# A change to a kernel

A Trainium2 kernel in raw Bass. Each change is traced through the code before it is run; then its result is given, and at the end why.

## The inputs

From the reference program:

~~~python
kernel_name = 'mk_gnn_preln_d4_gnn_r32_cd4fd2'
~~~

The reference program's inputs, by name, type and shape:

~~~text
x: float32 [3125, 64]
src: int32 [53125]
dst: int32 [53125]
edge_attr_64: float32 [53125, 64]
edge_weight: float32 [53125]
L1_gnn_W: float32 [64, 64]
L1_gnn_b: float32 [64]
L2_gnn_W_self: float32 [64, 64]
L2_gnn_W_neigh: float32 [64, 64]
L3_gnn_msg_W1: float32 [192, 128]
L3_gnn_msg_b1: float32 [128]
L3_gnn_msg_W2: float32 [128, 64]
L3_gnn_msg_b2: float32 [64]
L3_gnn_node_W1: float32 [128, 128]
L3_gnn_node_b1: float32 [128]
L3_gnn_node_W2: float32 [128, 64]
L3_gnn_node_b2: float32 [64]
L3_gnn_ln_scale: float32 [64]
L3_gnn_ln_offset: float32 [64]
~~~

## The kernel

This version passes the check below. Parts that the changes do not touch are left out, as marked.

~~~python
from contextlib import ExitStack
import concourse.bass as bass
from concourse import mybir
F32 = mybir.dt.float32
F16 = mybir.dt.float16
BF16 = mybir.dt.bfloat16
I32 = mybir.dt.int32
ALU = mybir.AluOpType
ACT = mybir.ActivationFunctionType
AX = mybir.AxisListType
N = 3125
E = 53125
D = 64
HID = 128
P = 128
NC = -(-N // P)
NPAD = NC * P
LASTN = N - (NC - 1) * P
T = -(-E // P)
FULL = E // P
TAIL = E - FULL * P
G = 4
Q = 4
IT = T // (G * Q)
ROUNDS = -(-NC // 4)
LAST_GROUP = T // G - 1
LAST_EDGES = E - LAST_GROUP * G * P
EPS = 1e-5
W = 128
assert T == G * Q * IT
# ... lines 31 to 36 left out
LASTB = NB - (NC - 1) * BC
KC, KG = 20, 5
LOW = 2048.0
NOWHERE = 4000
GW = 64
GROUPS = T // G
OUT_COLS = (slice(0, 12), slice(12, NC))
THR = 208
GP = 125
PASS_DEG, PASS_L0, PASS_L1, PASS_L2, PASS_L3 = 0, 1, 4, 5, 6
NPASS = 7
def general_path(nc, sem, base_row, x, src, dst, edge_attr, edge_weight, w1, b1, w2s, w2n, mw1, mb1, mw2, mb2,
                 nw1, nb1, nw2, nb2, ln_scale, ln_offset, out):
    with ExitStack() as ctx:
        def sb(name, shape, dt=F32):
            return ctx.enter_context(nc.sbuf_tensor(name, shape, dt))
        table = nc.dram_tensor("general_table", [N, D], F32, kind="Internal").ap()
        pr_table = nc.dram_tensor("general_pr_table", [N + W, HID], F32, kind="Internal").ap()
        drel_flat = nc.dram_tensor("general_drel_flat", [T * P], F32, kind="Internal").ap()
        raw_dst = sb("general_raw_dst", [P, 4, P], I32)
        raw_src = sb("general_raw_src", [P, 4, P], I32)
# ... lines 58 to 61 left out
        src_i = sb("general_src_i", [P, 4 * P], I32)
        wcol = sb("general_wcol", [P, 4 * P])
        ident = sb("general_ident", [P, P])
        iota_i = sb("general_iota_i", [P, P], I32)
        iota_row = sb("general_iota_row", [P, P])
        iota_ip = sb("general_iota_ip", [P, 1], I32)
# ... lines 68 to 70 left out
        w1_sb = sb("general_w1_sb", [D, D])
# ... lines 72 to 75 left out
        mw1_se = sb("general_mw1_se", [P, HID])
        mw1_r = sb("general_mw1_r", [D, HID])
        mb1_sb = sb("general_mb1_sb", [HID, 1])
        mw2_sb = sb("general_mw2_sb", [HID, D])
        mb2_row = sb("general_mb2_row", [1, G, D])
        nw1_h = sb("general_nw1_h", [D, HID])
        nw1_a = sb("general_nw1_a", [D, HID])
        nb1_sb = sb("general_nb1_sb", [HID, 1])
        nw2_sb = sb("general_nw2_sb", [HID, D])
        b1_bc = sb("general_b1_bc", [P, D])
# ... lines 86 to 88 left out
        xs = sb("general_xs", [GP, NC, D])
        hs = sb("general_hs", [GP, NC, D])
# ... lines 91 to 101 left out
        h_t = sb("general_h_t", [D, NC, GP])
        acc_t = sb("general_acc_t", [D, N + W])
# ... lines 104 to 116 left out
        big = ctx.enter_context(nc.psum_tensor("general_big", [P, 4, 512], F32))
        seg = ctx.enter_context(nc.psum_tensor("general_seg", [P, 4, 512], F32))
        big_nodes = big[:, :, :].rearrange("p a b -> p (a b)")[0:GP, 0:NC * D].rearrange("p (c d) -> p c d", d=D)
        ld_edges, ld_x, ld_w = sem("ld_edges"), sem("ld_x"), sem("ld_w")
        fills = sem("fills")
        pads = sem("pads")
# ... lines 123 to 145 left out
        ev = sem
        def on_sync(sp):
            sp.dma_start(xs[:, :, :], x.rearrange("(p c) d -> p c d", c=NC)).then_inc(ld_x, 16)
            sp.wait_ge(pads, 3)
            for raw, flat in ((raw_dst, dst), (raw_src, src), (raw_w, edge_weight)):
                sp.dma_start(raw[:, 0:3, :], flat[0:3 * P * P].rearrange("(c p e) -> p c e", p=P, e=P)).then_inc(ld_edges, 16)
                sp.dma_start(raw[0:FULL - 3 * P, 3, :], flat[3 * P * P:FULL * P].rearrange("(p e) -> p e", e=P)).then_inc(ld_edges, 16)
                sp.dma_start(raw[FULL - 3 * P:T - 3 * P, 3, 0:TAIL], flat[FULL * P:E].rearrange("(p e) -> p e", p=1)).then_inc(ld_edges, 16)
# ... lines 154 to 161 left out
            for a, b in loads:
                sp.dma_start(a, b).then_inc(ld_w, 16)
            sp.wait_ge(ev("drel_t_ready"), 1)
            sp.dma_start(drel_flat[0:3 * P * P].rearrange("(c p e) -> p c e", p=P, e=P), drel_t[:, 0:3, :]).then_inc(drel_stored, 16)
            sp.dma_start(drel_flat[3 * P * P:T * P].rearrange("(p e) -> p e", e=P), drel_t[0:T - 3 * P, 3, :]).then_inc(drel_stored, 16)
            sp.wait_ge(fills, 7)
            sp.dma_start(pr_table[N:N + W, :], ident[:, :]).then_inc(ev("pr_stored"), 16)
# ... lines 169 to 175 left out
            def l3_loads(it, q, base, edges):
                sp.wait_ge(seg_done[q], 1 + PASS_L3 * IT + it)
                if edges == G * P:
                    sp.dma_start(X[:, q, :, D:2 * D],
                                 edge_attr[bass.ds(base * P, G * P), :].rearrange("(j e) d -> e j d", e=P)).then_inc(edges_loaded[q], 16)
                else:
                    whole = edges // P
                    sp.dma_start(X[:, q, 0:whole, D:2 * D],
                                 edge_attr[base * P:(base + whole) * P, :].rearrange("(j e) d -> e j d", e=P)).then_inc(tail_loaded, 16)
                    sp.wait_ge(tail_loaded, 16)
                    sp.dma_start(X[0:edges - whole * P, q, whole, D:2 * D],
                                 edge_attr[(base + whole) * P:E, :]).then_inc(edges_loaded[q], 16)
                sp.dma_start(drel_bc[:, q, :], drel_flat[bass.ds(base * P, G * P)].partition_broadcast(P)).then_inc(drel_loaded[q], 16)
# ... lines 189 to 191 left out
                for j in range(G):
                    sp.dma_start(prw[:, q, j, :], pr_table[bass.ds(nodes[j], W), :]).then_inc(prw_loaded[q], 16)
# ... lines 194 to 199 left out
            sp.dma_start(out.rearrange("(p c) d -> p c d", c=NC), xs[:, :, :]).then_inc(ev("out_stored"), 16)
            sp.wait_ge(ev("out_stored"), 16)
        def on_gpsimd(pool):
            pool.memset(raw_dst[:, 3, :], 1000000).then_inc(pads, 1)
            pool.memset(raw_src[:, 3, :], 0).then_inc(pads, 1)
            pool.memset(raw_w[:, 3, :], 0.0).then_inc(pads, 1)
            pool.memset(ident[:, :], 0.0).then_inc(pool_chain, 1)
            pool.iota(iota_i[:, :], [[1, P]], base=0, channel_multiplier=0).then_inc(pool_chain, 1)
            pool.iota(iota_ip[:, :], [[1, 1]], base=0, channel_multiplier=1).then_inc(pool_chain, 1)
            pool.wait_ge(pool_chain, 3)
            pool.affine_select(out=ident[:, :], in_=ident[:, :], compare_op=ALU.not_equal, fill=1.0,
                               base=0, pattern=[[-1, P]], channel_multiplier=1).then_inc(fills, 1)
            pool.tensor_copy(iota_row[:, :], iota_i[:, :]).then_inc(fills, 1)
            pool.tensor_copy(iota_p[:, :], iota_ip[:, :]).then_inc(fills, 1)
            pool.memset(ones_row[:, :], 1.0).then_inc(fills, 1)
            pool.memset(neg_half[:, :], -0.5).then_inc(fills, 1)
            pool.memset(ow[:, :, :, :], 1.0).then_inc(fills, 1)
            pool.memset(X[:, :, :, :], 0.0).then_inc(fills, 1)
            def powers(k):
                pool.wait_ge(rstd_in, k)
                pool.tensor_tensor(st_b[:, :], st_a[:, :], neg_half[0:GP, :], ALU.pow).then_inc(rstd_out, 1)
            def gathers(g):
                pool.wait_ge(table_stored, 16 * (g + 1))
                with pool.Fori(0, IT) as it:
                    for q in range(Q):
                        pool.wait_ge(idx_ready[q], g * IT + it + 1)
                        pool.wait_ge(seg_done[q], 1 + (g + 1) * IT + it)
                        pool.sem_inc(gathers_begun, 1)
                        for j in range(G):
                            pool.indirect_dma_start(
                                out=X[:, q, j, 0:D], out_offset=None, in_=table,
                                in_offset=bass.IndirectOffsetOnAxis(ap=idx[:, q, j:j + 1], axis=0)).then_inc(gathered[q], 16)
            pool.wait_ge(fills, 7)
            powers(1)
            powers(2)
            powers(3)
            for g in range(3):
                gathers(g)
            powers(4)
            gathers(3)
            powers(5)
            gathers(4)
            powers(6)
            gathers(5)
            powers(7)
        def evacuate_h(act, layer):
            for k in range(ROUNDS):
                chunks = min(4, NC - 4 * k)
                act.wait_ge(ev(f"h_ps_{layer}"), k + 1)
                nc.scalar.copy(h_t[:, 4 * k:4 * k + chunks, :],
                               seg[0:D, k % 4, 0:chunks * GP].rearrange("d (c p) -> d c p", p=GP)).then_inc(ev(f"h_t_{layer}"), 1)
        def on_scalar(act):
            for free in x_t_ready + hid_ready + msg_ready:
                act.sem_inc(free, 1)
            def copy_idx(n, g, it, q):
                act.wait_ge(seg_done[q], 1 + n)
                nc.scalar.copy(idx[:, q, :], src_i[:, bass.ds(it * (Q * G) + q * G, G)]).then_inc(idx_ready[q], 1)
            act.wait_ge(ev("edge_cols"), 3)
            act.wait_ge(fills, 7)
            with act.Fori(0, IT) as it:
                for q in range(Q):
                    act.wait_ge(seg_done[q], 1 + it)
                    nc.scalar.copy(ow[:, q, :, 1], wcol[:, bass.ds(it * (Q * G) + q * G, G)]).then_inc(ev(f"ow_ready{q}"), 1)
# ... lines 263 to 277 left out
            with act.Fori(0, IT) as it:
                for q in range(Q):
                    copy_idx(PASS_L3 * IT + it, 5, it, q)
                for s in range(Q + 2):
                    if s < Q:
# ... lines 283 to 285 left out
                        nc.scalar.copy(x_t[:, r, :], big[:, r, :]).then_inc(x_t_ready[r], 1)
                    if 1 <= s <= Q:
# ... lines 288 to 290 left out
                        nc.scalar.activation(hid_t[:, r, :], big[:, 2 + r, :], ACT.Relu, bias=mb1_sb[:, 0:1]).then_inc(hid_ready[r], 1)
# ... lines 292 to 301 left out
            for k in range(ROUNDS):
                cols = min(4, NC - 4 * k) * GP
                act.wait_ge(ev("y1_ps"), k + 1)
                if k >= 2:
                    act.wait_ge(ev("y1_used"), k - 1)
                nc.scalar.activation(y1_t[:, k % 2, 0:cols], seg[:, k % 4, 0:cols], ACT.Relu, bias=nb1_sb[:, 0:1]).then_inc(ev("y1_ready"), 1)
        def on_tensor(pe):
# ... lines 309 to 327 left out
            def turn_acc(name):
                pe.wait_ge(acc_step, Q * G + turn_acc.passes * T)
# ... lines 330 to 347 left out
            pe.wait_ge(ld_w, 16 * 20)
            nc.tensor.transpose(big[0:D, 3, 0:D], w2s_sb[:, :], ident[0:D, 0:D])
            nc.tensor.transpose(big[0:D, 3, D:2 * D], w2n_sb[:, :], ident[0:D, 0:D]).then_inc(ev("w2_ps"), 1)
            edge_pass(0, lambda q, j: ow[:, q, j, :], wait_ow)
            pe.wait_ge(acc_step, Q * G + T)
# ... lines 353 to 381 left out
            pe.wait_ge(acc_step, Q * G + 6 * T)
# ... lines 383 to 396 left out
            with pe.Fori(0, IT) as it:
                for s in range(Q + 3):
# ... lines 399 to 430 left out
                    if s >= 3:
# ... lines 432 to 435 left out
                        pe.wait_ge(acc_step, Q * G - G + PASS_L3 * T + it * (Q * G) + q * G)
# ... lines 437 to 440 left out
            pe.wait_ge(acc_step, Q * G + NPASS * T)
            for k in range(ROUNDS + 1):
                if k < ROUNDS:
# ... lines 444 to 447 left out
                    nc.tensor.matmul(seg[:, k % 4, 0:n * GP], nw1_a[:, :],
                                     acc_t[:, 0:N].rearrange("d (p c) -> d c p", c=NC)[:, 4 * k:4 * k + n, :],
                                     start=False, stop=True).then_inc(ev("y1_ps"), 1)
# ... lines 451 to 456 left out
        def on_vector(dve):
# ... lines 458 to 485 left out
            def edge_pass(n, weighted=False, acc=acc_t, rows=D, l3=False):
                with dve.Fori(0, IT) as it:
# ... lines 488 to 501 left out
                    for q in range(Q):
# ... lines 503 to 508 left out
                        for j in range(G):
                            dve.wait_ge(acc_step, Q * G + n * T + base + j)
                            window = acc[:, bass.ds(nodes[j], W)]
                            dve.tensor_tensor(window, window, seg[0:rows, bank, j * W:(j + 1) * W], ALU.add).then_inc(acc_step, 1)
            dve.wait_ge(ld_edges, 9 * 16)
# ... lines 514 to 516 left out
            dve.tensor_copy(drel[:, :], big[:, 0, :]).then_inc(ev("edge_cols"), 1)
            dve.tensor_copy(src_i[:, :], big[:, 1, :]).then_inc(ev("edge_cols"), 1)
            dve.tensor_copy(wcol[:, :], big[:, 2, :]).then_inc(ev("edge_cols"), 1)
            dve.wait_ge(ev("edge_cols"), 3)
            dve.wait_ge(ev("w2_ps"), 1)
            dve.tensor_copy(w2s_t[:, :], big[0:D, 3, 0:D]).then_inc(ev("w2_t"), 1)
            dve.tensor_copy(w2n_t[:, :], big[0:D, 3, D:2 * D]).then_inc(ev("w2_t"), 1)
            dve.wait_ge(ev("w2_t"), 2)
            dve.wait_ge(ld_x, 16)
# ... lines 526 to 567 left out
            for k in range(ROUNDS):
                chunks = min(4, NC - 4 * k)
                dve.wait_ge(ev("conv1_ps"), k + 1)
                dve.tensor_copy(h_t[:, 4 * k:4 * k + chunks, :],
                                seg[0:D, k % 4, 0:chunks * GP].rearrange("d (c p) -> d c p", p=GP)).then_inc(ev("conv1_t"), 1)
# ... lines 573 to 575 left out
            link(dve.scalar_tensor_tensor(xs[:, :, :], tmp[:, :, :], 0.0, xs[:, :, :], ALU.max, ALU.add))
            pre_ln()
            link(dve.tensor_copy(cur[:, :, :], hs[:, :, :]))
# ... lines 579 to 585 left out
            link(dve.tensor_tensor(xs[:, :, :], xs[:, :, :], total[:, :, :], ALU.add))
            dve.wait_ge(ev("neigh_out"), 1)
            link(dve.tensor_tensor(tmp[:, :, :], big_nodes, per_node(rdeg), ALU.mult))
            link(dve.tensor_tensor(xs[:, :, :], xs[:, :, :], tmp[:, :, :], ALU.add))
            pre_ln()
            dve.wait_ge(table_stored, 16 * 5)
            link(dve.tensor_copy(cur[:, :, :], hs[:, :, :]))
# ... lines 593 to 595 left out
            edge_pass(PASS_L3, l3=True)
# ... lines 597 to 601 left out
            link(dve.tensor_tensor(hs[:, :, :], hs[:, :, :], cur[:, :, :], ALU.add))
            dve.tensor_tensor(xs[:, :, :], xs[:, :, :], hs[:, :, :], ALU.add).then_inc(ev("out_ready"), 1)
        return {'sync': on_sync, 'gpsimd': on_gpsimd, 'scalar': on_scalar, 'tensor': on_tensor, 'vector': on_vector}
def dense_path(nc, sem, base_row, x, src, dst, edge_attr, edge_weight, w1, b1, w2s, w2n, mw1, mb1, mw2, mb2,
               nw1, nb1, nw2, nb2, ln_scale, ln_offset, out):
    with ExitStack() as ctx:
        def sb(name, shape, dt=F32):
            return ctx.enter_context(nc.sbuf_tensor(name, shape, dt))
        table = nc.dram_tensor("table", [NPAD, D], F32, kind="Internal").ap()
        pr_table = nc.dram_tensor("pr_table", [NPAD + GW, HID], F32, kind="Internal").ap()
        drel_flat = nc.dram_tensor("drel_flat", [T * P], F32, kind="Internal").ap()
        A = sb("A", [P, NC, WIDE], F16)
        a_words = A[:, :, :].rearrange("p s d -> p (s d)").bitcast(F32)
        carved = {"prep": 0, "l3": 0}
        def carve(phase, n):
            at = carved[phase]
            carved[phase] = at + n
            assert at + n <= NC * WIDE // 2
            return a_words[:, at:at + n]
        raw_dst, raw_src, raw_w = (carve("prep", 4 * P) for _ in range(3))
        raw_dst, raw_src = raw_dst.bitcast(I32), raw_src.bitcast(I32)
        src_lo, src_hi, dst_lo, dst_hi = (carve("prep", 4 * P).bitcast(I32) for _ in range(4))
        drel_t, src_t, dst_t, key_r_t, key_l_t = (carve("prep", 4 * P) for _ in range(5))
        below = carve("prep", 4 * THR)
        starts = carve("prep", THR)
        starts_i = carve("prep", THR).bitcast(I32)
        w_res = carve("prep", 4 * P)
        group_base = carve("prep", 4).bitcast(I32)
        drel = sb("drel", [P, 4 * P])
        src_i = sb("src_i", [P, 4 * P], I32)
        wcol = sb("wcol", [P, 4 * P])
        first_row = sb("first_row", [1, THR], I32)
        ident = sb("ident", [P, P])
        iota_row = sb("iota_row", [P, P])
# ... lines 636 to 642 left out
        ones_bf = sb("ones_bf", [P, P], BF16)
        neg_half = sb("neg_half", [P, NC])
        join = sb("join", [P, D])
# ... lines 646 to 652 stand in the diff
        pair = sb("pair", [P, NC * 2 * D])
        acc_mem = sb("acc_mem", [P, NPAD + GW])
        st_a = sb("st_a", [P, NC])
# ... lines 656 to 662 left out
        idx = sb("idx", [P, Q, G], I32)
        key_r, key_l, dst_c = (pair[:, k * 4 * P:(k + 1) * 4 * P] for k in range(3))
        total = pair[:, NC * D:2 * NC * D].rearrange("p (c d) -> p c d", d=D)
        hop = pair[:, 0:NC * D].rearrange("p (c d) -> p c d", d=D)
        rows1 = pair[:, 0:Q * G * D].rearrange("p (q j d) -> p q j d", q=Q, j=G)
# ... lines 668 to 675 stand in the diff
        w_parts = acc_mem[:, :].bitcast(BF16)[:, 2 * KB * (NC * B + P):2 * KB * (NC * B + P) + 4 * P * 4].rearrange("p (t v) -> p t v", v=4)
        rel_at = 2 * KB * (NC * B + P) + 4 * P * 4
        rel = acc_h[:, rel_at:rel_at + 2 * (BC * KB + KC)].rearrange("p (r v) -> p r v", r=2)
        half = NC * 2 * D
# ... lines 680 to 687 stand in the diff
        X = carve("l3", Q * G * 2 * D).rearrange("p (q j d) -> p q j d", q=Q, j=G)
        onehot3 = carve("l3", Q * G * GW).rearrange("p (q j w) -> p q j w", q=Q, j=G)
        onehot_t = carve("l3", Q * G * P)[0:GW, :].rearrange("p (q e) -> p q e", q=Q)
        drel_bc = carve("l3", Q * G * P)[0:GW, :].rearrange("p (q e) -> p q e", q=Q)
        prw = carve("l3", Q * HID)[0:GW, :].rearrange("p (q h) -> p q h", q=Q)
        x_t = carve("l3", 2 * G * P).rearrange("p (r e) -> p r e", r=2)
# ... lines 694 to 700 stand in the diff
        mw2_sb = carve("l3", D)
        mb2_bc = carve("l3", G * D)
# ... lines 703 to 710 stand in the diff
        scale_bc = carve("l3", D)
        offset_bc = carve("l3", D)
        turn2_ring = acc_mem[:, 0:2 * 4 * P].rearrange("p (r e) -> p r e", r=2)
        scratch = a_words[:, NC * WIDE // 2 - NC * D:NC * WIDE // 2].rearrange("p (c d) -> p c d", d=D)
        big = ctx.enter_context(nc.psum_tensor("big", [P, 4, 512], F32))
# ... lines 716 to 724 stand in the diff
        block_kept = [sem(f"block_kept{b}") for b in range(2)]
        hot_d_ready = [sem(f"hot_d_ready{g}") for g in range(KG)]
        hot_d_used = [sem(f"hot_d_used{g}") for g in range(KG)]
# ... lines 728 to 751 left out
        ev = sem
        def round_nodes(n, k):
            return big[:, (n * ROUNDS + k) % 4, 0:4 * D].rearrange("p (c d) -> p c d", d=D)
        def per_node(v):
            return v[:, :].rearrange("p (c a) -> p c a", a=1).broadcast_to([P, NC, D])
        def load_nodes(eng, row, at, n, top):
            _, v = nc.values_load_multi_w_load_instructions(
# ... lines 759 to 781 stand in the diff
            sp.dma_start(drel_flat[0:3 * P * P].rearrange("(c p e) -> p c e", p=P, e=P), flat_t[:, 0:3, :]).then_inc(drel_stored, 16)
            sp.dma_start(drel_flat[3 * P * P:T * P].rearrange("(p e) -> p e", e=P), flat_t[0:T - 3 * P, 3, :]).then_inc(drel_stored, 16)
            sp.wait_ge(fills, 9)
            sp.dma_start(pr_table[NPAD:NPAD + GW, :], ident[0:GW, :]).then_inc(ev("pr_stored"), 16)
            sp.wait_ge(table_ready, 1)
            sp.dma_start(table.rearrange("(c p) d -> p c d", p=P), cur[:, :, :]).then_inc(table_stored, 16)
# ... lines 788 to 794 stand in the diff
                         *((mb2_bc[:, j * D:(j + 1) * D], mb2.partition_broadcast(P)) for j in range(G))):
                sp.dma_start(a, b).then_inc(ld_l3, 16)
            sp.wait_ge(table_ready, 2)
            sp.dma_start(table.rearrange("(c p) d -> p c d", p=P), hs).then_inc(table_stored, 16)
            sp.wait_ge(ev("pr_ready"), 1)
            sp.dma_start(pr_table[0:NPAD, :].rearrange("(c p) h -> p c h", p=P), pr_sb).then_inc(ev("pr_stored"), 16)
            sp.wait_ge(ev("pr_stored"), 32)
            sp.wait_ge(drel_stored, 32)
            def l3_loads(it, q, base, edges):
                sp.wait_ge(hid_done[q % 2], 1 + 2 * it + q // 2)
                if edges == G * P:
                    sp.dma_start(X[:, q, :, D:2 * D],
                                 edge_attr[bass.ds(base * P, G * P), :].rearrange("(j e) d -> e j d", e=P)).then_inc(edges_loaded[q], 16)
                else:
                    whole = edges // P
                    sp.dma_start(X[:, q, 0:whole, D:2 * D],
                                 edge_attr[base * P:(base + whole) * P, :].rearrange("(j e) d -> e j d", e=P)).then_inc(tail_loaded, 16)
                    sp.wait_ge(tail_loaded, 16)
                    sp.dma_start(X[0:edges - whole * P, q, whole, D:2 * D],
                                 edge_attr[(base + whole) * P:E, :]).then_inc(edges_loaded[q], 16)
                sp.dma_start(drel_bc[:, q, :], drel_flat[bass.ds(base * P, G * P)].partition_broadcast(GW)).then_inc(drel_loaded[q], 16)
                node = load_nodes(sp, base_row, base, 1, N - 1)[0]
                sp.dma_start(prw[:, q, :], pr_table[bass.ds(node, GW), :]).then_inc(prw_loaded[q], 16)
# ... lines 818 to 822 left out
            for k, cols in enumerate(OUT_COLS):
                sp.wait_ge(ev("out_ready"), k + 1)
                whole = min(cols.stop, NC - 1)
# ... lines 826 to 837 stand in the diff
                               base=0, pattern=[[-1, P]], channel_multiplier=1).then_inc(fills, 1)
            for tile, pattern, per_partition in (
# ... lines 840 to 855 left out
            def gathers(g, rows, slot_free):
                pool.wait_ge(table_stored, 16 * (g + 1))
                with pool.Fori(0, IT) as it:
                    for q in range(Q):
# ... lines 860 to 862 left out
                        for j in range(G):
                            pool.indirect_dma_start(
                                out=rows[:, q, j, 0:D], out_offset=None, in_=table,
                                in_offset=bass.IndirectOffsetOnAxis(ap=idx[:, q, j:j + 1], axis=0)).then_inc(gathered[q], 16)
# ... lines 867 to 871 left out
            def relatives(c, blocks, slot):
                firsts = load_nodes(pool, first_row, c * BC, blocks, T)
                if not isinstance(c, int) or c >= 2:
                    pool.wait_ge(hot_d_used[KG - 1], c)
                for j in range(blocks):
                    pool.tensor_tensor(rel[:, slot, j * KB:(j + 1) * KB], key_l[:, bass.ds(firsts[j], KB)],
                                       block_key[:, bass.ds(c * BC + j, 1)].broadcast_to([P, KB]), ALU.subtract)
                pool.tensor_tensor(rel[:, slot, BC * KB:BC * KB + KC], dst_c[:, bass.ds(firsts[0], KC)],
                                   chunk_start[:, bass.ds(c, 1)].broadcast_to([P, KC]), ALU.subtract).then_inc(rel_ready, 1)
# ... lines 881 to 895 left out
            pool.wait_ge(ld_x, 32)
# ... lines 897 to 936 left out
        def copy_idx(it, q):
            nc.scalar.copy(idx[:, q, :], src_i[:, bass.ds(it * (Q * G) + q * G, G)]).then_inc(idx_ready[q], 1)
        def on_scalar(act):
# ... lines 940 to 957 left out
            def keep_blocks(c, blocks):
                firsts = load_nodes(act, first_row, c * BC + 1, BC, T)
                for j in range(blocks):
# ... lines 961 to 964 left out
                    nc.scalar.copy(A[:, :, bass.ds(c * P + j * B, B)],
                                   big[:, j % 4, 0:NC * B].rearrange("p (s d) -> p s d", d=B)).then_inc(block_kept[b], 1)
            last_hot(0, 0, load_nodes(act, first_row, 0, 1, T)[0])
# ... lines 968 to 970 left out
            def copy_sums(n):
                for k in range(ROUNDS):
# ... lines 973 to 976 left out
                    nc.scalar.copy(sums_t[:, k % 2, 0:cols], seg[:, 2 + k % 2, 0:cols]).then_inc(ev("sums_t"), 1)
# ... lines 978 to 981 left out
            for k in range(ROUNDS):
# ... lines 983 to 986 left out
                nc.scalar.copy(turn1[:, k % 2, 0:n], seg[0:D, k % 2, 0:n]).then_inc(ev("turn1_ready"), 1)
# ... lines 988 to 995 left out
            for k in range(ROUNDS):
# ... lines 997 to 999 left out
                    act.wait_ge(ev("turn2_used"), k - 1)
                nc.scalar.copy(turn2_ring[:, k % 2, 0:n], seg[:, k % 2, 0:n]).then_inc(ev("turn2_ready"), 1)
# ... lines 1002 to 1008 stand in the diff
                nc.scalar.copy(pr_sb[:, 4 * k:4 * k + chunks, :],
                               big[:, k % 4, 0:chunks * HID].rearrange("p (c h) -> p c h", h=HID)).then_inc(ev("pr_copied"), 1)
            act.wait_ge(ev("pr_copied"), ROUNDS)
            act.sem_inc(ev("pr_ready"), 1)
            act.wait_ge(ld_l3, 15 * 16)
# ... lines 1014 to 1018 left out
            def copy_rows(it, q):
# ... lines 1020 to 1022 left out
                nc.scalar.copy(x_t[:, r, :], big[:, r, :]).then_inc(x_t_ready[r], 1)
            def hidden(it, q):
# ... lines 1025 to 1027 left out
                nc.scalar.activation(hid_t[:, r, :], big[:, 2 + r, :], ACT.Relu, bias=mb1_sb).then_inc(hid_ready[r], 1)
            def message(it, q):
# ... lines 1030 to 1035 left out
                nc.scalar.activation(msg[:, r, :, :], seg[:, 2 + r, 0:G * D].rearrange("p (j d) -> p j d", d=D),
                                     ACT.Relu).then_inc(msg_ready[r], 1)
            steps(act, [(0, next_idx), (3, copy_rows), (4, hidden), (5, message)])
            for k in range(ROUNDS):
                n = min(4, NC - 4 * k) * P
                act.wait_ge(ev("y1_ps"), k + 1)
                if k >= 2:
                    act.wait_ge(ev("y1_used"), k - 1)
                nc.scalar.activation(y1_t[:, k % 2, 0:n], seg[:, k % 4, 0:n], ACT.Relu, bias=nb1_sb).then_inc(ev("y1_ready"), 1)
        def on_tensor(pe):
# ... lines 1046 to 1063 left out
            pe.wait_ge(ld_w, 16 * 5)
            nc.tensor.transpose(banks[7][:, 0:D], w2_cat[:, :], ident[0:D, 0:D]).then_inc(ev("w2_ps"), 1)
# ... lines 1066 to 1121 left out
            for k in range(ROUNDS + 1):
                if k < ROUNDS:
                    if k >= 2:
                        pe.wait_ge(ev("turn1_ready"), k - 1)
                    for c in range(4 * k, min(4 * k + 4, NC)):
                        op = nc.tensor.transpose(seg[0:D, k % 2, (c % 4) * P:(c % 4 + 1) * P], cur[:, c, :], ident[:, :])
                    op.then_inc(ev("turn1_ps"), 1)
                if k >= 1:
                    pe.wait_ge(ev("turn1_ready"), k)
                    for c in range(4 * k - 4, min(4 * k, NC)):
                        op = nc.tensor.matmul(big_nodes[:, c, :], turn1[:, (k - 1) % 2, (c % 4) * P:(c % 4 + 1) * P], w1_sb[:, :],
# ... lines 1133 to 1135 left out
            with pe.Fori(0, IT) as it:
                for q in range(Q):
# ... lines 1138 to 1140 left out
                    for j in range(G):
                        op = nc.tensor.matmul(seg[0:D, q, 0:GW], rows1[:, q, j, :], onehot1[:, q, j, :],
                                              start=(j == 0), stop=(j == G - 1))
                    op.then_inc(seg_done[q], 1)
            pe.wait_ge(acc_step, Q + GROUPS)
            for c in range(NC):
                op = nc.tensor.matmul(big_nodes[:, c, :], acc_t[:, c * P:(c + 1) * P], w1_sb[:, :], start=False, stop=True,
# ... lines 1148 to 1153 left out
            for k in range(ROUNDS + 1):
                if k < ROUNDS:
                    if k >= 2:
                        pe.wait_ge(ev("turn2_ready"), k - 1)
                    for c in range(4 * k, min(4 * k + 4, NC)):
                        op = nc.tensor.transpose(seg[:, k % 2, (c % 4) * P:(c % 4 + 1) * P], h_nb[:, c, :], ident[:, :])
# ... lines 1160 to 1165 left out
                    op.then_inc(ev("turn2_used"), 1)
            pe.wait_ge(ev("h_L3"), 1)
            for k in range(ROUNDS):
# ... lines 1169 to 1182 stand in the diff
            pe.wait_ge(ev("mb2_ready"), 1)
            def turn_rows(it, q):
                r, k = q % 2, it * 2 + q // 2
# ... lines 1186 to 1188 left out
                for j in range(G):
                    op = nc.tensor.transpose(big[:, r, j * P:(j + 1) * P], X[:, q, j, :], ident[:, :])
                op.then_inc(transposed[r], 1)
            def hidden_sums(it, q):
# ... lines 1193 to 1197 left out
                nc.tensor.matmul(big[:, 2 + r, :], mw1_se, x_t[:, r, :], start=True, stop=False)
                nc.tensor.matmul(big[:, 2 + r, :], prw[:, q, :], onehot_t[:, q, :], start=False, stop=True).then_inc(hid_done[r], 1)
            def message_sums(it, q):
# ... lines 1201 to 1203 left out
                nc.tensor.matmul(seg[:, 2 + r, 0:G * D], ones_bf[:, :], mb2_sum, start=True, stop=True)
                for j in range(G):
                    op = nc.tensor.matmul(seg[:, 2 + r, j * D:(j + 1) * D], hid_t[:, r, j * P:(j + 1) * P],
                                          mw2_sb, start=False, stop=True, skip_group_check=True)
                op.then_inc(msg_done[r], 1)
            def window_sums(it, q):
# ... lines 1210 to 1212 left out
                pe.wait_ge(acc_step, it * Q + (Q + GROUPS + q - 1))
                for j in range(G):
                    op = nc.tensor.matmul(seg[0:D, r, 0:GW], msg[:, r, j, :], onehot3[:, q, j, :],
# ... lines 1216 to 1218 left out
            pe.wait_ge(acc_step, Q + 2 * GROUPS)
            for k in range(ROUNDS + 1):
                if k < ROUNDS:
                    n = min(4, NC - 4 * k) * P
# ... lines 1223 to 1230 stand in the diff
                        op = nc.tensor.matmul(big_nodes[:, c, :], y1_t[:, (k - 1) % 2, (c % 4) * P:(c % 4 + 1) * P], nw2_sb,
                                              start=True, stop=True)
                    op.then_inc(ev("y1_used"), 1)
        def on_vector(dve):
# ... lines 1235 to 1263 left out
            def one_hots(n, onehot, weighted, it, q):
                dve.wait_ge(seg_done[q], it + (1 + n * IT))
                for j in range(G):
                    t = it * (Q * G) + (q * G + j)
                    if weighted:
                        op = dve.tensor_scalar(onehot[:, q, j, :], iota_row[:, 0:GW], drel[:, bass.ds(t, 1)], wcol[:, bass.ds(t, 1)],
                                               ALU.is_equal, ALU.mult)
                    else:
                        op = dve.tensor_scalar(onehot[:, q, j, :], iota_row[:, 0:GW], drel[:, bass.ds(t, 1)], None, ALU.is_equal)
                op.then_inc(onehot_ready[q], 1)
            def add_window(n, bank, it, q):
                node = load_nodes(dve, base_row, it * (Q * G) + q * G, 1, N - 1)[0]
                dve.wait_ge(seg_done[q], it + (2 + n * IT))
                dve.wait_ge(acc_step, it * Q + (Q + n * GROUPS + q))
                window = acc_t[:, bass.ds(node, GW)]
                dve.tensor_tensor(window, window, seg[0:D, bank, 0:GW], ALU.add).then_inc(acc_step, 1)
            def receivers(it, q):
# ... lines 1281 to 1287 stand in the diff
            dve.tensor_scalar(dst_hi, raw_dst, 4, 7, ALU.logical_shift_right, ALU.logical_shift_left)
            dve.tensor_scalar(dst_lo, raw_dst, B - 1, None, ALU.bitwise_and)
            dve.tensor_scalar(src_hi, raw_src, 7, 4, ALU.logical_shift_right, ALU.logical_shift_left)
# ... lines 1291 to 1295 left out
            dve.tensor_tensor(drel_t.rearrange("p (c e) -> p c e", e=P), raw_dst.rearrange("p (c e) -> p c e", e=P),
                              group_base.rearrange("p (c a) -> p c a", a=1).broadcast_to([P, 4, P]), ALU.subtract).then_inc(ev("drel_t_ready"), 1)
# ... lines 1298 to 1312 left out
            def block_hots(c, blocks, slot):
                firsts = load_nodes(dve, first_row, c * BC, blocks, T)
# ... lines 1315 to 1317 left out
                groups = 0
                for j in range(blocks):
                    b = j % 2
                    dve.wait_ge(block_built[b], c * (BC // 2) + j // 2 + 1)
                    for k in range(KB - 1 if j in ACT_HOTS else KB):
                        dve.tensor_scalar(hot_r[:, b, k, :], iota_r[:, :], key_r[:, bass.ds(firsts[j] + k, 1)], None, ALU.is_equal)
                    equal_four(hot_l[:, b, :, :], rel[:, slot, j * KB:(j + 1) * KB]).then_inc(hots_ready[b], 1)
                    while groups < (j + 1) * KG // blocks:
                        dve.wait_ge(hot_d_used[groups], 1 + c)
                        equal_four(hot_d[:, groups, :, :], rel[:, slot, BC * KB + 4 * groups:BC * KB + 4 * groups + 4]).then_inc(hot_d_ready[groups], 1)
                        groups += 1
# ... lines 1329 to 1389 left out
            for m, cols in enumerate(bank_cols):
# ... lines 1391 to 1393 left out
                link(dve.tensor_tensor(conv, conv, per_feature(b1_bc[:, :])[:, cols, :], ALU.add))
                link(dve.scalar_tensor_tensor(xs[:, cols, :], conv, 0.0, xs[:, cols, :], ALU.max, ALU.add))
                centre(hs, xs[:, :, :], cur[:, :, :], cols)
            spread()
            link(dve.scalar_tensor_tensor(hs, hs, 0.0, per_node(st_b), ALU.max, ALU.mult))
            split_features(0, hs, cur[:, :, :])
            dve.sem_inc(ev("parts_ready"), 1)
            link(dve.memset(nb[:, NC - 1, :], 0.0))
            for k in range(ROUNDS):
# ... lines 1403 to 1405 left out
                link(dve.tensor_tensor(nb[rows, cols, :], round_nodes(3, k)[rows, 0:cols.stop - cols.start, :],
# ... lines 1407 to 1411 left out
            for m, cols in enumerate(bank_cols):
                dve.wait_ge(ev("turn2_used"), min(2 * m + 2, ROUNDS))
                link(dve.tensor_tensor(xs[:, cols, :], xs[:, cols, :], big_nodes[:, cols, :], ALU.add))
                centre(hs, xs[:, :, :], cur[:, :, :], cols)
            spread()
            link(dve.scalar_tensor_tensor(hs, hs, 0.0, per_node(st_b), ALU.max, ALU.mult))
            dve.sem_inc(table_ready, 1)
            dve.sem_inc(ev("h_L3"), 1)
            link(dve.memset(acc_t, 0.0))
            dve.wait_ge(ld_l3, 15 * 16)
# ... lines 1422 to 1427 left out
            link(dve.tensor_tensor(xs[:, :, :], xs[:, :, :], hs, ALU.add))
            link(dve.tensor_tensor(xs[:, :, :], xs[:, :, :], per_feature(offset_bc), ALU.add))
            for m, cols in enumerate(bank_cols):
                dve.wait_ge(ev("y1_used"), min(2 * m + 2, ROUNDS))
                link(dve.tensor_tensor(nb[:, cols, :], big_nodes[:, cols, :], per_feature(nb2_bc)[:, cols, :], ALU.add))
                centre(cur[:, :, :], nb, scratch, cols)
                link(dve.tensor_tensor(cur[:, cols, :], cur[:, cols, :], per_feature(scale_bc)[:, cols, :], ALU.mult))
            spread()
# ... lines 1436 to 1442 stand in the diff
        sems = {}
        def sem(name):
            if name not in sems:
                sems[name] = ctx.enter_context(nc.semaphore(name))
            return sems[name]
        base_row = ctx.enter_context(nc.sbuf_tensor("base_row", [1, T + G], I32))
        crowded = ctx.enter_context(nc.sbuf_tensor("crowded", [1, 1], I32))
        base_loaded, base_steps, crowded_ready = sem("base_loaded"), sem("base_steps"), sem("crowded_ready")
        with nc.sbuf_tensor("tile_block", [1, 2, T], I32) as tile_block, nc.sbuf_tensor("same", [1, 3, T], F32) as same:
            pass
        general = general_path(nc, sem, base_row[:, :], *args)
        dense = dense_path(nc, sem, base_row[:, :], *args)
        block = ctx.enter_context(nc.Block())
        def is_crowded(eng):
# ... lines 1457 to 1461 left out
        @block.sync
        def _(sp):
# ... lines 1464 to 1475 stand in the diff
                dense["gpsimd"](pool)
        @block.scalar
        def _(act):
            with act.If(is_crowded(act)):
                general["scalar"](act)
            with act.Else():
                dense["scalar"](act)
        @block.tensor
        def _(pe):
            with pe.If(is_crowded(pe)):
                general["tensor"](pe)
            with pe.Else():
                dense["tensor"](pe)
        @block.vector
        def _(dve):
            dve.memset(base_row[:, T:T + G], N - 1).then_inc(base_steps, 1)
            dve.memset(same[:, :, :], 0.0).then_inc(base_steps, 1)
            dve.wait_ge(base_loaded, 32)
            dve.tensor_scalar(tile_block[:, 0, :], base_row[:, 0:T], 4, None, ALU.logical_shift_right).then_inc(base_steps, 1)
            dve.tensor_scalar(tile_block[:, 1, :], base_row[:, 0:T], 7, None, ALU.logical_shift_right).then_inc(base_steps, 1)
            dve.wait_ge(base_steps, 4)
            for k, span in ((0, KB - 1), (1, KC - 1)):
                dve.tensor_tensor(same[:, k, 0:T - span], tile_block[:, k, 0:T - span], tile_block[:, k, span:T],
                                  ALU.is_equal).then_inc(base_steps, 1)
            dve.tensor_tensor(same[:, 2, :], base_row[:, G:T + G], base_row[:, 0:T], ALU.subtract).then_inc(base_steps, 1)
# ... lines 1501 to 1506 stand in the diff
            with dve.Else():
                dense["vector"](dve)
_INS = ['x', 'src', 'dst', 'edge_attr_64', 'edge_weight', 'L1_gnn_W', 'L1_gnn_b', 'L2_gnn_W_self', 'L2_gnn_W_neigh',
# ... lines 1510 to 1530 left out
~~~

## The check

Each version is built for the chip and then run in the instruction-level simulator with its race detector on. The run must end, and the outputs must be finite and agree with the reference within bounds. A version can fail by a data race, a semaphore race, a deadlock, NaN or inf, wrong values, a read of memory that it has not written, or a refusal by the build. The simulator fills memory that was never written with NaN and refuses most reads of bytes that still belong to an earlier tile. The race detector takes semaphore waits and drains, with what follows from them, as order. Queue order serves between TensorE's matmuls and transposes, except in the row-tile case below; on another engine it does not order a compute instruction's write after an earlier compute instruction's read, whatever the distance. It also counts as data races, when nothing orders them, two engines on one PSUM bank and 32-partition quadrant, reads included; two matmuls from different row tiles of one tiling mode into one bank and quadrant; and two Pool instructions in which different Q7 cores both read or both write the same 16 partitions, the cores being counted from each operand's start partition. A wait on an engine's compute instruction covers its earlier compute instructions. Most reads of SBUF or PSUM bytes last written under another tensor's name are refused, padding included.

## Change 1, to the kernel above

~~~diff
--- before.py
+++ after.py
@@ -646,7 +646,7 @@
         w1_sb = sb("w1_sb", [D, D])
         w2_cat = sb("w2_cat", [D, 2 * D])
         w2_t = sb("w2_t", [2 * D, D])
-        mw1_r = sb("mw1_r", [D, HID])
+        mw1_r = sb("mw1_r", [P, HID])[D:2 * D, :]
         b1_bc = sb("b1_bc", [P, D])
         xs = sb("xs", [P, NC, D])
         cur = sb("cur", [P, NC, D])
@@ -668,8 +668,8 @@
         onehot1 = pair[:, Q * G * D:Q * G * (D + GW)].rearrange("p (q j w) -> p q j w", q=Q, j=G)
         turn1 = pair[0:D, Q * G * (D + GW):Q * G * (D + GW) + 2 * 4 * P].rearrange("p (r e) -> p r e", r=2)
         h_nb = pair[:, :].rearrange("p (c d) -> p c d", d=2 * D)
-        hs = h_nb[:, :, 0:D]
-        nb = h_nb[:, :, D:2 * D]
+        nb = h_nb[:, :, 0:D]
+        hs = h_nb[:, :, D:2 * D]
         acc_h = acc_mem[:, :].bitcast(F16)
         hot_r = acc_h[:, 0:2 * KB * NC * B].rearrange("p (b k v) -> p b k v", b=2, k=KB)
         hot_l = acc_h[:, 2 * KB * NC * B:2 * KB * (NC * B + P)].rearrange("p (b v k) -> p b v k", b=2, k=KB)
@@ -680,8 +680,8 @@
         x_parts = [m.bitcast(F16)[:, 0:half].rearrange("p (s k d) -> p s k d", k=2, d=D)
                    for m in (acc_mem[:, 0:half // 2], pair[:, 0:half // 2])]
         sums_t = acc_mem[:, half // 2:half // 2 + 2 * 4 * P].rearrange("p (r e) -> p r e", r=2)
-        ln_tmp = acc_mem[:, 0:NC * D].rearrange("p (c d) -> p c d", d=D)
         acc_t = acc_mem[0:D, :]
+        h_t = acc_mem[D:2 * D, 0:NPAD]
         hot_d = cur[:, :, :].rearrange("p c d -> p (c d)").bitcast(F16)[:, 0:KG * 4 * P].rearrange("p (g v k) -> p g v k", g=KG, k=4)
         low, high = (cur[:, :, :].rearrange("p c d -> p (c d)")[:, at:at + NC // 5 * D // 2].rearrange("p (c d) -> p c d", d=D // 2)
                      for at in (KG * 4 * P // 2, KG * 4 * P // 2 + NC // 5 * D // 2))
@@ -694,7 +694,6 @@
         hid_t = carve("l3", 2 * G * P).rearrange("p (r e) -> p r e", r=2)
         msg = carve("l3", 2 * G * D).rearrange("p (r j d) -> p r j d", r=2, j=G)
         pr_sb = carve("l3", NC * HID).rearrange("p (c h) -> p c h", h=HID)
-        h_t = carve("l3", NPAD)[0:D, :]
         y1_t = carve("l3", 2 * 4 * P).rearrange("p (r e) -> p r e", r=2)
         mw1_se = carve("l3", HID)
         mb1_sb = carve("l3", 1)
@@ -703,8 +702,7 @@
         mb2_rest = carve("l3", G * D)
         mb2_parts = carve("l3", 3 * G * D // 2).bitcast(BF16).rearrange("p (k d) -> p k d", k=3)
         mb2_sum = carve("l3", G * D // 2).bitcast(BF16)
-        nw1_h = carve("l3", HID)[0:D, :]
-        nw1_a = carve("l3", HID)[0:D, :]
+        nw1_ah = carve("l3", HID)
         nb1_sb = carve("l3", 1)
         nw2_sb = carve("l3", D)
         nb2_bc = carve("l3", D)
@@ -716,9 +714,9 @@
         seg = ctx.enter_context(nc.psum_tensor("seg", [P, 4, 512], F32))
         big_nodes = big[:, :, :].rearrange("p a b -> p (a b)")[:, 0:NC * D].rearrange("p (c d) -> p c d", d=D)
         banks = [big[:, b, :] for b in range(4)] + [seg[:, b, :] for b in range(4)]
-        ld_edges, ld_x, ld_w, ld_l3 = sem("ld_edges"), sem("ld_x"), sem("ld_w"), sem("ld_l3")
+        ld_edges, ld_x, ld_w, ld_l3 = sem("dense_ld_edges"), sem("ld_x"), sem("ld_w"), sem("ld_l3")
         fills = sem("fills")
-        pads = sem("pads")
+        pads = sem("dense_pads")
         drel_stored = sem("drel_stored")
         hots_ready = [sem(f"hots_ready{b}") for b in range(2)]
         block_built = [sem(f"block_built{b}") for b in range(2)]
@@ -759,23 +757,24 @@
                 row[0:1, bass.ds(at, n)], engines=[eng.engine], min_val=0, max_val=top,
                 skip_runtime_bounds_check_because="node or tile numbers, bounded where they were made")
             return v
-        def on_sync(sp):
-            sp.wait_ge(pads, 5)
+        def load_edges(sp):
+            sp.wait_ge(pads, 4)
             for raw, flat in ((raw_dst, dst), (raw_src, src), (raw_w, edge_weight)):
                 raw = raw.rearrange("p (c e) -> p c e", e=P)
                 sp.dma_start(raw[:, 0:3, :], flat[0:3 * P * P].rearrange("(c p e) -> p c e", p=P, e=P)).then_inc(ld_edges, 16)
                 sp.dma_start(raw[0:FULL - 3 * P, 3, :], flat[3 * P * P:FULL * P].rearrange("(p e) -> p e", e=P)).then_inc(ld_edges, 16)
                 sp.dma_start(raw[FULL - 3 * P:T - 3 * P, 3, 0:TAIL], flat[FULL * P:E].rearrange("(p e) -> p e", p=1)).then_inc(ld_edges, 16)
-            whole = 3 * P // G
-            for j in range(G):
-                sp.dma_start(group_base[j:P:G, 0:3], dst[0:whole * G * P].rearrange("(c a e) -> a c e", c=3, e=G * P)[:, :, 0],
+            for c in range(4):
+                groups = min(P // G, GROUPS - c * P // G)
+                sp.dma_start(group_base[0:groups * G, c:c + 1],
+                             bass.AP(dst.tensor, c * P * P, [[G * P, groups], [0, G], [1, 1]]),
                              allow_slow_non_contiguous=True).then_inc(ld_edges, 16)
-                sp.dma_start(group_base[j:T - 3 * P:G, 3:4], bass.AP(dst.tensor, whole * G * P, [[G * P, GROUPS - whole], [1, 1]]),
-                             allow_slow_non_contiguous=True).then_inc(ld_edges, 16)
+        def on_sync(sp):
             sp.dma_start(xs[:, 0:NC - 1, :], x[0:(NC - 1) * P, :].rearrange("(c p) d -> p c d", p=P)).then_inc(ld_x, 16)
+            sp.wait_ge(ev("x_padded"), 1)
             sp.dma_start(xs[0:LASTN, NC - 1, :], x[(NC - 1) * P:N, :]).then_inc(ld_x, 16)
-            for a, b in ((w1_sb[:, :], w1), (w2_cat[:, 0:D], w2s), (w2_cat[:, D:2 * D], w2n),
-                         (mw1_r[:, :], mw1[D:2 * D, :]), (b1_bc[:, :], b1.partition_broadcast(P))):
+            for a, b in ((w1_sb[:, :], w1), (w2_cat[:, 0:D], w2n), (w2_cat[:, D:2 * D], w2s),
+                         (mw1_r, mw1[D:2 * D, :]), (b1_bc[:, :], b1.partition_broadcast(P))):
                 sp.dma_start(a, b).then_inc(ld_w, 16)
             sp.wait_ge(ev("drel_t_ready"), 1)
             flat_t = drel_t.rearrange("p (c e) -> p c e", e=P)
@@ -788,7 +787,7 @@
             sp.wait_ge(ev("adjacency_over"), 1)
             for a, b in ((mw1_se[0:D, :], mw1[0:D, :]), (mw1_se[D:2 * D, :], mw1[2 * D:3 * D, :]),
                          (mb1_sb, mb1.rearrange("(p a) -> p a", a=1)), (mw2_sb, mw2),
-                         (nw1_h, nw1[0:D, :]), (nw1_a, nw1[D:2 * D, :]),
+                         (nw1_ah[0:D, :], nw1[D:2 * D, :]), (nw1_ah[D:2 * D, :], nw1[0:D, :]),
                          (nb1_sb, nb1.rearrange("(p a) -> p a", a=1)), (nw2_sb, nw2),
                          (nb2_bc, nb2.partition_broadcast(P)),
                          (scale_bc, ln_scale.partition_broadcast(P)), (offset_bc, ln_offset.partition_broadcast(P)),
@@ -826,12 +825,13 @@
                 sp.dma_start(out[cols.start * P:whole * P, :].rearrange("(c p) d -> p c d", p=P), xs[:, cols.start:whole, :]).then_inc(ev("out_stored"), 16)
             sp.dma_start(out[(NC - 1) * P:N, :], xs[0:LASTN, NC - 1, :]).then_inc(ev("out_stored"), 16)
             sp.wait_ge(ev("out_stored"), 48)
-        def on_gpsimd(pool):
+        def pad_edges(pool):
             pool.memset(raw_dst[:, 3 * P:4 * P], NOWHERE).then_inc(pads, 1)
             pool.memset(raw_src[:, 3 * P:4 * P], 0).then_inc(pads, 1)
             pool.memset(raw_w[:, 3 * P:4 * P], 0.0).then_inc(pads, 1)
-            pool.memset(xs[:, NC - 1, :], 0.0).then_inc(pads, 1)
             pool.memset(group_base, 0).then_inc(pads, 1)
+        def on_gpsimd(pool):
+            pool.memset(xs[:, NC - 1, :], 0.0).then_inc(ev("x_padded"), 1)
             pool.memset(ident[:, :], 0.0).then_inc(pool_chain, 1)
             pool.wait_ge(pool_chain, 1)
             pool.affine_select(out=ident[:, :], in_=ident[:, :], compare_op=ALU.not_equal, fill=1.0,
@@ -1002,7 +1002,7 @@
             for k in range(ROUNDS):
                 n = min(4, NC - 4 * k) * P
                 act.wait_ge(ev("h_ps"), k + 1)
-                nc.scalar.copy(h_t[:, 4 * k * P:4 * k * P + n], seg[0:D, k % 4, 0:n]).then_inc(ev("h_t"), 1)
+                nc.scalar.copy(h_t[:, 4 * k * P:4 * k * P + n], seg[D:2 * D, k % 4, 0:n]).then_inc(ev("h_t"), 1)
             for k in range(ROUNDS):
                 chunks = min(4, NC - 4 * k)
                 act.wait_ge(ev("pr_ps"), k + 1)
@@ -1169,14 +1169,14 @@
                 if k >= 4:
                     pe.wait_ge(ev("h_t"), k - 3)
                 for c in range(4 * k, min(4 * k + 4, NC)):
-                    op = nc.tensor.transpose(seg[0:D, k % 4, (c % 4) * P:(c % 4 + 1) * P], hs[:, c, :], ident[:, :])
+                    op = nc.tensor.transpose(seg[:, k % 4, (c % 4) * P:(c % 4 + 1) * P], h_nb[:, c, :], ident[:, :])
                 op.then_inc(ev("h_ps"), 1)
             for k in range(ROUNDS):
                 pe.wait_ge(ev("h_t"), k + 1)
                 if k >= 4:
                     pe.wait_ge(ev("pr_copied"), k - 3)
                 for c in range(4 * k, min(4 * k + 4, NC)):
-                    op = nc.tensor.matmul(big[:, k % 4, (c % 4) * HID:(c % 4 + 1) * HID], h_t[:, c * P:(c + 1) * P], mw1_r[:, :], start=True, stop=True)
+                    op = nc.tensor.matmul(big[:, k % 4, (c % 4) * HID:(c % 4 + 1) * HID], h_t[:, c * P:(c + 1) * P], mw1_r, start=True, stop=True)
                 op.then_inc(ev("pr_ps"), 1)
             pe.wait_ge(ev("pr_copied"), ROUNDS)
             pe.wait_ge(ld_l3, 15 * 16)
@@ -1223,8 +1223,7 @@
                     cols = slice(4 * k * P, 4 * k * P + n)
                     if k >= 4:
                         pe.wait_ge(ev("y1_ready"), k - 3)
-                    nc.tensor.matmul(seg[:, k % 4, 0:n], nw1_h, h_t[:, cols], start=True, stop=False)
-                    nc.tensor.matmul(seg[:, k % 4, 0:n], nw1_a, acc_t[:, cols], start=False, stop=True).then_inc(ev("y1_ps"), 1)
+                    nc.tensor.matmul(seg[:, k % 4, 0:n], nw1_ah, acc_mem[:, cols], start=True, stop=True).then_inc(ev("y1_ps"), 1)
                 if k >= 1:
                     pe.wait_ge(ev("y1_ready"), k)
                     for c in range(4 * k - 4, min(4 * k, NC)):
@@ -1281,7 +1280,7 @@
                 dve.wait_ge(hid_done[q % 2], 1 + 2 * it + q // 2)
                 dve.wait_ge(drel_loaded[q], (it + 1) * 16)
                 dve.tensor_scalar(onehot_t[:, q, :], drel_bc[:, q, :], iota_p[0:GW, 0:1], None, ALU.is_equal).then_inc(onehot_t_ready[q], 1)
-            dve.wait_ge(ld_edges, (9 + 2 * G) * 16)
+            dve.wait_ge(ld_edges, 13 * 16)
             dve.wait_ge(fills, 9)
             link(dve.tensor_copy(join[0:D, :], ident[0:D, 0:D]))
             link(dve.tensor_scalar(join[D:2 * D, :], ident[D:2 * D, D:2 * D], 1.0 / LOW, None, ALU.mult))
@@ -1436,7 +1435,7 @@
             for cols in OUT_COLS:
                 link(dve.tensor_tensor(cur[:, cols, :], cur[:, cols, :], per_node(st_b)[:, cols, :], ALU.mult))
                 dve.tensor_tensor(xs[:, cols, :], xs[:, cols, :], cur[:, cols, :], ALU.add).then_inc(ev("out_ready"), 1)
-        return {'sync': on_sync, 'gpsimd': on_gpsimd, 'scalar': on_scalar, 'tensor': on_tensor, 'vector': on_vector}
+        return {'load_edges': load_edges, 'pad_edges': pad_edges, 'sync': on_sync, 'gpsimd': on_gpsimd, 'scalar': on_scalar, 'tensor': on_tensor, 'vector': on_vector}
 def build(nc, *args):
     dst = args[2]
     with ExitStack() as ctx:
@@ -1464,12 +1463,14 @@
             sp.dma_start(base_row[:, 0:FULL], dst[0:FULL * P].rearrange("(a t e) -> a t e", a=1, e=P)[:, :, 0],
                          allow_slow_non_contiguous=True).then_inc(base_loaded, 16)
             sp.dma_start(base_row[:, FULL:T], dst[FULL * P:FULL * P + 1].rearrange("(a t) -> a t", a=1)).then_inc(base_loaded, 16)
+            dense["load_edges"](sp)
             with sp.If(is_crowded(sp)):
                 general["sync"](sp)
             with sp.Else():
                 dense["sync"](sp)
         @block.gpsimd
         def _(pool):
+            dense["pad_edges"](pool)
             with pool.If(is_crowded(pool)):
                 general["gpsimd"](pool)
             with pool.Else():
@@ -1501,6 +1502,7 @@
             dve.wait_ge(base_steps, 7)
             dve.tensor_scalar(same[:, 2, :], same[:, 2, :], GW - 0.5, None, ALU.is_gt).then_inc(base_steps, 1)
             dve.wait_ge(base_steps, 8)
+            dve.wait_ge(sem("dense_ld_edges"), 13 * 16)
             dve.tensor_reduce(crowded[:, :], same[:, :, :].rearrange("a k t -> a (k t)"), AX.X, ALU.max).then_inc(crowded_ready, 1)
             with dve.If(is_crowded(dve)):
                 general["vector"](dve)
~~~

### Trace

1. Hunks in order.
   - `mw1_r` becomes rows 64..127 of a [128, 128] tensor.
   - `nb` and `hs` swap halves inside `h_nb`.
   - `ln_tmp` goes. `h_t` becomes `acc_mem[64:128, 0:3200]` instead of an l3 carve.
   - `nw1_h` and `nw1_a` merge into `nw1_ah` [128, HID].
   - The dense path's edge and pad semaphores become `dense_ld_edges` and `dense_pads`.
   - `load_edges` is split from `on_sync`. The pads count is 4, with four `group_base` DMAs using a step of 0, and `x_padded` guards the tail of `xs`.
   - `w2_cat` halves swap, and `nw1_ah` gets two loads.
   - `pad_edges` is split from `on_gpsimd`.
   - `h_t` is copied from `seg[64:128]`, and the transpose takes all of `h_nb`.
   - The pr matmul takes the AP `mw1_r`; the y1 matmul pair becomes one.
   - The DVE wait is 13*16, and the returned dict gains two entries.
   - In `build`, `load_edges` and `pad_edges` run before the branch, and DVE waits for `dense_ld_edges` before `tensor_reduce`.

2. Swap of halves. The transpose of `w2_cat` now has w2n in rows 0..63 and w2s in rows 64..127. The turn2 transpose of `h_nb[:, c, :]` has nb in rows 0..63 and hs in rows 64..127. The two orders agree. `hop`, `total`, `rows1` and `onehot1` are defined from `pair` directly and do not move.

3. Operands of the pr matmul. `h_t[:, c*P:(c+1)*P]` and `mw1_r` both lie on partitions 64..127, K = 64, so the start partitions agree at 64. The source `seg[D:2 * D, k % 4, 0:n]` holds the hs rows of the full transpose, which writes 128 partitions. The operands are legal and the values right. `mw1_r` is filled by `(mw1_r, mw1[D:2 * D, :])` under `ld_w`.

4. Does `h_t` in `acc_mem` collide with `turn2_ring` = `acc_mem[:, 0:1024]`? The last reads of the ring are PE matmuls. DVE waits for `turn2_used` before `sem_inc(ev("h_L3"), 1)`, PE waits for `h_L3`, and ScalarE writes `h_t` only after `h_ps`. That chain orders the ring's reads before the write. `link(dve.memset(acc_t, 0.0))` touches partitions 0..63 only, disjoint from 64..127.

5. y1 sum. `acc_mem[:, cols]` has acc in rows 0..63 and h in rows 64..127; `nw1_ah` has `nw1[D:2D]` and then `nw1[0:D]`. The products match the old pair. PE has waited for `h_t` in the pr rounds, for `ld_l3` and for `acc_step` at Q + 2*GROUPS. The l3 loads still number 15: the eleven before the generator (mw1_se twice, mb1, mw2, two nw1 parts, nb1, nw2, nb2, scale, offset) plus G = 4. The count stands.

6. Any remaining use of `ln_tmp` would sit in omitted lines; the printed users name `scratch` or `cur`. No fault can be drawn from this.

7. Counts of the moved loads. T = ceil(53125/128) = 416, FULL = 415, GROUPS = 104. Edge DMAs are 3*3 = 9 plus 4, so 13*16 is right. For c = 0..2 `groups` is min(32, 104 - 32c) = 32; for c = 3 it is 8, giving partitions 0..31. The source start c*16384 with step 512 names the first edge of each group, repeated 4 times. Values are right. The destination has 128 x 1 elements and the source 32 x 4 x 1, the same count; the Trainium skill does not say whether the builder wants equal dims. `pads` reaches 4 by the four memsets.

8. Padding of `xs`: the memset increments `x_padded`, sync waits for it before the tail load. Ordered.

9. Moved loads against the other branch: `is_crowded` rests on `crowded_ready`, which follows `dve.wait_ge(sem("dense_ld_edges"), 13 * 16)`. Every engine therefore enters its branch after the loads landed, and the loads came after the pads. The general path's tensors, which reuse the same space, are safe from them. The new semaphore names also keep the general counts `pads` 3 and `ld_edges` 9*16 clean.

10. Who else owns A's bytes before the branch? `build` has `with nc.sbuf_tensor("tile_block", [1, 2, T], I32) as tile_block, nc.sbuf_tensor("same", [1, 3, T], F32) as same: pass`. Both are released at once, yet DVE uses them in the prologue. `general_path` then allocates and releases inside its own `ExitStack`. `dense_path` does the same, and its first tensor is `A = sb("A", [P, NC, WIDE], F16)`. With release on leaving the context, A begins where `tile_block` began, right after `base_row` and `crowded`.

11. Byte ranges on partition 0, from A's start, ignoring small padding. `tile_block` is 2*416*4 = 3328 bytes, 0..3328. `same` is 3*416*4 = 4992 bytes, 3328..8320. The prep carves are 2048 bytes each: `raw_dst` 0..2048, `raw_src` 2048..4096, `raw_w` 4096..6144. All three lie on bytes of the two scratch tensors. `group_base`, at word 7904, lies beyond them.

12. Was this safe earlier? Before the change, the pad memsets and edge DMAs ran inside `Else`, after `crowded_ready`, which the `tensor_reduce` reading `same` increments. That wait ordered every use of the scratch before A's first write. The move takes these writes out from behind it.

13. First trip by hand. DVE begins with `dve.memset(same[:, :, :], 0.0)`, writing bytes 3328..8320 on partition 0. Pool begins with `pad_edges`: `raw_src[:, 3 * P:4 * P]` is bytes 2048 + 1536 = 3584..4096, and `raw_w[:, 3 * P:4 * P]` is bytes 5632..6144. Both are inside `same`. Neither engine waits for anything of the other before these writes: DVE has no wait ahead of its memset, Pool none printed ahead of its own. These are two unordered writes.

14. More of the same kind. Pool's `raw_dst[:, 3 * P:4 * P]`, bytes 1536..2048, meets DVE's `tile_block[:, 0, :]`, bytes 0..1664, and `tile_block[:, 1, :]`, 1664..3328. The sync DMAs wait only for `pads` at 4, then write all three raw buffers while DVE makes and reads `tile_block` and `same`. The new DVE wait for 13*16 comes after those computations, before the `tensor_reduce` only. It orders the final read but not the earlier ones. By then `same` may hold edge numbers, which would also trip the check on names.

15. Could padding or placement part them? Alignment moves the borders by tens of bytes; the overlap is thousands. Only an allocator that never reuses a released address would separate them, and the two paths share one SBUF by reuse.

16. Forecast. The unordered memsets at the very start come first and do not depend on schedule: Pool on `raw_src`/`raw_w` against DVE on `same`. A refused read of foreign bytes, through `same` or `tile_block`, could come only later; the DMA shape in step 7 is a lesser doubt. A data race is expected.

Verdict before the run: it fails with a data race (chance of passing: 10 in 100).

### Result

The version failed with a data race.

~~~text
RaceCondition: Single-core race (core 0)
WRITE(same) without proper synchronization with prior op WRITE(A) which is Pool instruction #6, but this WRITE is only synchronized with Pool instructions through #4.
Prior Instruction I-659 :  PL Memset out=[dt.int32@A_set+896:[[39200, 128], [1, 128]]] mode=Const constant=0  update:S[dense_pads]++1
Current Instruction I-6675 : DVE Memset out=[dt.float32@same_set:[[1248, 1], [1, 1248]]] mode=Const constant=0  update:S[base_steps]++1
~~~

## Trying a fix

Step 13 found this. The Pool memset at `A_set+896` words is `raw_src[:, 3 * P:4 * P]`, byte 3584; the DVE memset of 1248 words is `same`. The scratch must avoid all early writes; permanent storage likely does not fit, so it is moved inside A.

~~~diff
--- before.py
+++ after.py
@@ -1448,5 +1448,5 @@
         crowded = ctx.enter_context(nc.sbuf_tensor("crowded", [1, 1], I32))
         base_loaded, base_steps, crowded_ready = sem("base_loaded"), sem("base_steps"), sem("crowded_ready")
-        with nc.sbuf_tensor("tile_block", [1, 2, T], I32) as tile_block, nc.sbuf_tensor("same", [1, 3, T], F32) as same:
+        with nc.sbuf_tensor("early_loads", [1, 4 * 4 * P], F32), nc.sbuf_tensor("tile_block", [1, 2, T], I32) as tile_block, nc.sbuf_tensor("same", [1, 3, T], F32) as same:
             pass
         general = general_path(nc, sem, base_row[:, :], *args)
~~~

The spacer takes bytes 0 to 8192, so `tile_block` and `same` end near 16512. The raw buffers end at 6144 and `group_base` starts at 31616, hence no early write meets them. Later writes still follow `crowded_ready`. Peak space is unchanged, since all three are released. The remaining risks are the repeated-source DMAs, the allocator's placement and the untested half swap, any of which the first fault may have hidden. Chance of passing: 77 in 100.

The patched version passed the check.

The run confirms that this placement removes the race and that no fault hidden behind it fails the check; the patched version was not run on a chip. The patch cures the fault without an added wait, and keeps the early loads. That permanent scratch likely does not fit rests on left-out lines. That the later writes follow `crowded_ready` also rests on the left-out body of `is_crowded`. No printed assert ties the spacer to the carves: if `group_base` or the raw buffers move, the overlap can return unnoticed at build.

## Why change 1 failed

The deciding rule is the check's own: two engines may write the same bytes only where a semaphore wait or a drain, with what follows from them, orders the writes. The Trainium skill's overview page agrees that engines run in parallel and that unsynced access to the same memory is a real hazard. Before the change, the pad memsets and edge loads stood inside the `Else`, behind `crowded_ready`. A chip could lose `raw_src` or `raw_w` entries on partition 0, or read edge data as the crowded flag (not run).

The trace in hindsight. Steps 10 to 13 decided it. Step 13 has one slip: DVE does not begin with the memset of `same`, since `dve.memset(base_row[:, T:T + G], N - 1)` stands before it. That memset waits for nothing on Pool either, so the race stands. Step 10 rested on the allocator reusing released bytes, which the message bears out. Step 15 is right that alignment could not part the bytes, but too wide in saying that only an allocator without reuse would: the spacer parts them by placement, under the same allocator. The patched version keeps the `group_base` DMAs, so its pass settles step 7's doubt about their shapes for builder and simulator. Step 6 rested on left-out lines about `ln_tmp`, and the build got past it. Step 14's further overlaps, DVE scratch against Pool's `raw_dst` and the sync loads, follow from the same byte ranges, though the message names one pair; the patched version has none of them.

To carry over. When loads or memsets are hoisted above a branch, list which released scratch tensors share their bytes and are still in use there, and check that a wait which covers the last use of that scratch precedes the first hoisted write that meets it; a wait before the last scratch read alone is not enough. Where no wait does, keep the bytes apart.
